# A change to a kernel

A Trainium2 kernel in raw Bass. Each change is traced through the code before it is run; then its result is given, and at the end why.

## The inputs

From the reference program:

~~~python
kernel_name = 'mk_lm_tower_d1_tok_ids768_r4_b79e98'
~~~

The reference program's inputs, by name, type and shape:

~~~text
x: int32 [2, 1024]
L0_tok_link_ids: int32 [8]
L0_tok_wte: float32 [50257, 192]
L0_tok_gamma: float32 [192]
L0_tok_beta: float32 [192]
L0_tok_W_proj: float32 [512, 192]
L0_tok_W_val: float32 [512, 192]
L0_tok_W_out: float32 [192, 512]
L0_tok_value_traces: float32 [8, 64, 64]
L0_attn_W_qkv: float32 [192, 576]
L0_attn_b_qkv: float32 [576]
L0_attn_W_proj: float32 [192, 192]
L0_attn_b_proj: float32 [192]
L0_attn_W_gp: float32 [192, 49]
L0_attn_alpha: float32 []
L0_ffn_phi: float32 [64, 16, 192]
L0_ffn_ln_g: float32 [64, 192]
L0_ffn_ln_b: float32 [64, 192]
L0_ffn_w1: float32 [64, 192, 384]
L0_ffn_b1: float32 [64, 384]
L0_ffn_w2: float32 [64, 384, 192]
L0_ffn_b2: float32 [64, 192]
~~~

## The kernel

This version passes the check below. Parts that the changes do not touch are left out, as marked.

~~~python
from contextlib import ExitStack
import concourse.bass as bass
from concourse import mybir
F32 = mybir.dt.float32
F32R = mybir.dt.float32r
I32 = mybir.dt.int32
ALU = mybir.AluOpType
ACT = mybir.ActivationFunctionType
AX = mybir.AxisListType.X
P = 128
def build(nc, a, out):
    D = a["L0_tok_wte"].shape[1]
    _, _, HD = a["p_wp"].shape
    _, HP, DT = a["p_vt"].shape
    HEADS = 2 * HP
    _, _, G = a["p_wpg"].shape
    G -= D
    _, _, NE = a["p_ln"].shape
    NP = a["p_phi"].shape[2] // NE
    NG, _, W1C, HID = a["p_w1"].shape
    NB, S, _ = out.shape
    NL = a["p_ints"].shape[1] - 2 * NB * S // P - NB
    DB = D - P
    Q = 64
    KT = S // P
    NT = NB * KT
# ... lines 27 to 30 left out
    XC = P + 2 * DB
    NX = NB * (KT + 1)
    W2N = D + G + 1
# ... lines 34 to 50 left out
    with ctx:
        ident = sb("ident", [P, P])
# ... lines 53 to 62 left out
        aw = sb("aw", [P, 4])
# ... lines 64 to 79 left out
        X1H, X1L, qAh, qAl, qB, gD, gL, gP = ([] for _ in range(8))
# ... lines 81 to 84 left out
            for names, tile in ((qAh, "qAh"), (qAl, "qAl"), (qB, "qB"), (gD, "gD"), (gL, "gL"), (gP, "gP")):
# ... lines 86 to 115 left out
        pr = sb("pr", [P, NT, W2N], where=values)
# ... lines 117 to 124 left out
        ones = sb("ones", [P, P], where=front)
# ... lines 126 to 139 left out
        mm_ = sb("mm", [P, HP, D], where=front)
# ... lines 141 to 161 left out
        uP = sb("uP", [P, NB, D], F32R, late)
        gw = sb("gw", [P, NT, P], where=params)
# ... lines 164 to 174 left out
        gm = sb("gm", [P, NT], where=biases)
        gs = sb("gs", [P, NT], where=biases)
# ... lines 177 to 181 left out
        kAh, kAl, kB1, kB2 = (t[:, 0:XC] for t in kv)
# ... lines 183 to 205 left out
        ps = ctx.enter_context(nc.psum_tensor("ps", [P, 8, 512], F32))
        def bank(k, n=1):
            return ps[:, k:k + n, :].rearrange("p k c -> p (k c)")
        names = """in_ids in_tok in_wp in_attn in_mix in_phi barrier v_chain a_chain p_chain x1l_zeroed
              ones_ready half_ready mask_ready cnt_filled cnt_ready front_stats front_rstd xh_ready xT_filled xh_copied xl_ready
              wp_hi setup_filled setup_hi setup_taken beta_ready q_filled q_squared q_normed qw_ready qm_ready gram_done
              cprime_done cc_ready bp_filled bs_ready xm_ready update_done r1_ready traces_done
              update_taken tt_ready mix_done mm_ready xl_ones wn_ready h_filled h_stats h_rstd h_taken x1_ready x1T_filled
              x1h_ready x1l_ready pr_filled pr_taken g_gelu g_shifted g_exp gw_ready gwT_filled gwT_hi gwT_taken
              u_filled u_taken qp_filled qph_taken qpl_taken alpha_exp s_filled gw_filled s_copied z_ready e_ready
# ... lines 216 to 232 left out
        LAG = 4
        def meet(eng, n):
            eng.drain().then_inc(m["barrier"], 1)
# ... lines 236 to 241 stand in the diff
        ON_DVE = [(b, k) for b in range(NB) for k in range(KT) if (b, k) not in ON_POOL]
        def logit_bank(i):
            return 2 * (i % 2) if i < KT else 0
# ... lines 245 to 262 left out
        def half_of(blk):
            b, hf = divmod(blk, S // 512)
            return b, slice(hf * 512, (hf + 1) * 512)
# ... lines 266 to 271 left out
        SETUP = ["beta", "kA", "kB1", "kB2", "nB2", "nB1", "nA", "vA", "vB1", "vB2"]
# ... lines 273 to 283 left out
        def store_half(eng, jj):
            o4 = out.rearrange("b (q k j) d -> b q j k d", k=KT, j=2)
            for i in range(0, NT, 4):
                b, k = divmod(i, KT)
# ... lines 288 to 290 left out
        def _(sp):
            sp.dma_start(ints[:], a["p_ints"]).then_inc(m["in_ids"], 16)
            sp.dma_start(wpT[:], a["p_wp"]).then_inc(m["in_wp"], 16)
            sp.wait_ge(m["front_stats"], 2)
            sp.dma_start(wT[:], a["p_qkv"]).then_inc(m["in_attn"], 16)
            sp.dma_start(wpg[:], a["p_wpg"]).then_inc(m["in_attn"], 16)
            sp.dma_start(wvT[:], a["p_wv"]).then_inc(m["in_mix"], 16)
            sp.dma_start(vt[:], a["p_vt"]).then_inc(m["in_mix"], 16)
# ... lines 299 to 307 stand in the diff
                r = g % RING
                sp.dma_start(w1r[r], a["p_w1"][g]).then_inc(w1_loaded[r], 16)
            def load_w2(g):
                r = g % RING
                sp.dma_start(w2r[r], a["p_w2"][g]).then_inc(w2_loaded[r], 16)
            sp.wait_ge(m["bias_ready"], 1)
            load_w1(0)
            load_w2(0)
            sp.wait_ge(m["pair_done"], PAIRS)
# ... lines 317 to 323 stand in the diff
                sp.wait_ge(m["hid_filled"], g + 1)
                load_w1(g + RING)
                sp.wait_ge(m["y_ready"], g + 1)
                load_w2(g + RING)
            store_half(sp, 0)
            sp.wait_ge(m["stored"], 16 * 2 * NT // 4)
        @block.gpsimd
        def _(pool):
            pc = [0]
            def link(ins):
                pc[0] += 1
                ins.then_inc(m["p_chain"], 1)
                pool.wait_ge(m["p_chain"], pc[0])
            nc.gpsimd.memset(mhalf[:], -0.5)
            nc.gpsimd.memset(ones[:], 1.0).then_inc(m["ones_ready"], 1)
# ... lines 339 to 346 left out
            def front_factors(lo, hi):
                t = slice(lo, hi)
                pool.wait_ge(m["front_stats"], hi)
                link(nc.gpsimd.tensor_tensor(rstd[:, t], ve[:, t], mhalf[:, 0:hi - lo], ALU.pow))
                nc.gpsimd.tensor_tensor(nmr[:, t], nmean[:, t], rstd[:, t], ALU.mult).then_inc(m["front_rstd"], hi - lo)
# ... lines 352 to 371 left out
            for b in range(NB):
                nc.gpsimd.memset(X1L[b][DB:P, 1, :].bitcast(F32), 1.0).then_inc(m["xl_ones"], 1)
            def rsqrt(i, eps):
                link(nc.gpsimd.tensor_scalar(ve[:, i:i + 1], mv[:, i, 1:2], eps, None, ALU.add))
                return nc.gpsimd.tensor_tensor(rstd[:, i:i + 1], ve[:, i:i + 1], mhalf[:, 0:1], ALU.pow)
            def ln_factors(i, eps, done):
                link(rsqrt(i, eps))
                nc.gpsimd.tensor_scalar(nmr[:, i:i + 1], mv[:, i, 0:1], rstd[:, i:i + 1], -1.0,
                                        ALU.mult, ALU.mult).then_inc(done, 1)
# ... lines 381 to 390 stand in the diff
            nc.gpsimd.memset(X2L[DB:P, :, 1, :].bitcast(F32), 0.0).then_inc(m["ones_written"], 1)
            pool.wait_ge(m["ones_written"], 1)
            pool.wait_ge(m["ph_summed"], 1)
            link(nc.gpsimd.tensor_scalar(prs[:], pss[:], 1e-6, None, ALU.add))
# ... lines 395 to 403 left out
            def xs_factors(b, j):
                t = slice(2 * j, 2 * j + 2)
                pool.wait_ge(m["xs_stats"], PAIRS * b + j + 1)
                link(nc.gpsimd.tensor_tensor(xve[:, b, t], xve[:, b, t], mhalf[:, 0:2], ALU.pow))
                nc.gpsimd.tensor_tensor(xnb[:, b, t], xnb[:, b, t], xve[:, b, t], ALU.mult).then_inc(m["xs_rstd"], 1)
            def shift(b, k):
                pool.wait_ge(m["ctop_ready"], b + 1)
                ls_free(pool, b, k)
                nc.gpsimd.tensor_tensor(ls(b, k), ec(b * KT + k), ctop[:], ALU.subtract).then_inc(m["d_shifted"], 1)
# ... lines 413 to 424 left out
                xs_factors(0, j)
            for x in ON_POOL[4:]:
# ... lines 427 to 433 stand in the diff
                nc.gpsimd.tensor_copy(pick[:, g % PB, :].rearrange("p (e r) -> p e r", e=GE),
                                      sel[:, GE * g:GE * (g + 1)].bitcast(F32).unsqueeze(2).broadcast_to([P, GE, NB * NP])
# ... lines 436 to 438 left out
            for g in range(NG):
# ... lines 440 to 445 left out
                rows = slice((g % 2) * GE * NP, (g % 2 + 1) * GE * NP)
                y4 = ys_dram[g].rearrange("(j b s) d -> b j s d", b=NB, s=NP)
                for b in range(NB):
                    nc.gpsimd.dma_start(ys[rows, t % YR, b, :], y4[b]).then_inc(ys_loaded[t % YR], 16)
        @block.tensor
        def _(pe):
# ... lines 452 to 497 left out
            mm(bank(3)[:, 0:1], ones[:], msum[:], start=True, stop=True).then_inc(m["cnt_filled"], 1)
# ... lines 499 to 503 left out
            def tok_T(i):
# ... lines 505 to 509 left out
                nc.tensor.transpose(d[:, P:2 * P], xh[:, i % 3, P:P + 2 * DB], ident[:]).then_inc(m["xT_filled"], 1)
# ... lines 511 to 578 left out
            pe.wait_ge(m["setup_taken"], at["kB2"] + 1)
# ... lines 580 to 586 left out
            pe.wait_ge(m["wn_ready"], NB)
            def mixed(i):
# ... lines 589 to 593 left out
                product(h_bank(i)[:, 0:D], lambda h, n: XH[0:n, h, c], lambda h, n: XL[0:n, h, c],
                        nAh[:], nAl[:], nB1[:], nB2[:]).then_inc(m["h_filled"], 1)
            def x1_T(i):
# ... lines 597 to 600 left out
                nc.tensor.transpose(d[:, 0:P], x1t[:, i % 3, 0:P], ident[:])
                nc.tensor.transpose(d[:, P:2 * P], x1t[:, i % 3, P:P + 2 * DB], ident[:]).then_inc(m["x1T_filled"], 1)
            def value_proj(i):
# ... lines 604 to 606 left out
                if i >= 2:
                    pe.wait_ge(m["pr_taken"], i - 1)
                b, k = divmod(i, KT)
                c = slice(k * P, (k + 1) * P)
                product(bank(5 + i % 2)[:, 0:W2N], lambda h, n: X1H[b][0:n, h, c], lambda h, n: X1L[b][0:n, h, c],
                        vAh, vAl, vB1, vB2).then_inc(m["pr_filled"], 1)
            pe.wait_ge(m["xl_ones"], 1 + NB)
            for s in range(NT + 5):
# ... lines 615 to 620 left out
                if 3 <= s < NT + 3:
                    x1_T(s - 3)
                if s == 3:
# ... lines 624 to 662 stand in the diff
                    pe.wait_ge(m["l_copied"], held[0] + 1)
                for hf in range(2):
                    d = bank(hf)
                    c = slice(hf * 512, (hf + 1) * 512)
                    mm(d, qAh[b][:, n], X1H[b][:, 0, c], start=True, stop=False)
                    mm(d, qAl[b][:, n], X1H[b][:, 0, c], start=False, stop=False)
                    mm(d, qAh[b][:, n], X1L[b][:, 0, c], start=False, stop=False)
                    mm(d, qB[b][:, n], X1H[b][:, 1, c], start=False, stop=False)
                    last = mm(d, qB[b][:, n], X1L[b][:, 1, c], start=False, stop=True)
# ... lines 672 to 676 left out
                for hf in range(2):
                    d = bank(2 + hf)
                    c = slice(hf * 512, (hf + 1) * 512)
                    mm(d, gP[b][:, n], gD[b][:, c], start=True, stop=False)
                    last = mm(d, gP[b][:, n], gL[b][:, c], start=False, stop=True)
                last.then_inc(m["gw_filled"], 1)
            def turn(i):
                pe.wait_ge(m["e_ready"], i + 1)
                if i >= 1:
# ... lines 686 to 691 stand in the diff
                for k in range(KT):
                    last = nc.tensor.transpose(bank(4 + k // 4)[:, (k % 4) * P:(k % 4 + 1) * P],
                                               zz[:, i % 2, k * P:(k + 1) * P], ident[:])
                    if k % 4 == 3:
                        last.then_inc(m["et_filled"], 1)
            def attend(i):
                b, k = divmod(i, KT)
                n = slice(k * P, (k + 1) * P)
# ... lines 700 to 702 left out
                mm(d[:, 256:256 + D], gD[b][:, n], uP[:, b, :], start=True, stop=False)
                mm(d[:, 256:256 + D], gL[b][:, n], uP[:, b, :], start=False, stop=True)
                for k in range(KT):
# ... lines 706 to 709 left out
                    last = mm(d[:, 0:D], et[:, k, :], pr[:, b * KT + k, 1:1 + D], start=(k == 0), stop=(k == KT - 1))
                last.then_inc(m["o_filled"], 1)
            def x2_T(i):
# ... lines 713 to 719 left out
                nc.tensor.transpose(d[:, P:2 * P], x2(i)[:, 1 + P:1 + P + 2 * DB], ident[:]).then_inc(m["x2T_filled"], 1)
# ... lines 721 to 754 left out
            def top_T():
                pe.wait_ge(m["l_copied"], NT)
                pe.wait_ge(m["top_ready"], 2 * (KT - 1))
                for t in range(ST):
                    last = nc.tensor.transpose(bank(t // 4)[:, (t % 4) * P:(t % 4 + 1) * P], top[:, t * P:(t + 1) * P], ident[:])
                last.then_inc(m["top_turned"], 1)
            def top_row():
                pe.wait_ge(m["col_max"], 1)
                pe.wait_ge(m["x2l_ready"], NT)
                for t in range(ST):
                    last = mm(bank(2 + t // 4)[:, (t % 4) * P:(t % 4 + 1) * P], colm[:, t:t + 1].broadcast_to([P, P]), ident[:],
                              start=True, stop=True)
                last.then_inc(m["ctop_filled"], 1)
            def xs_T(b, j):
# ... lines 769 to 771 left out
                for half in range(2):
                    for t in (2 * j, 2 * j + 1):
                        last = nc.tensor.transpose(bank(4 + j)[:, half * 256 + (t % 2) * P:half * 256 + (t % 2 + 1) * P],
                                                   xs[:, t, half * P:(half + 1) * P], ident[:])
                last.then_inc(m["xsT_filled"], 1)
# ... lines 777 to 784 stand in the diff
                    x2_T(KT)
                    x2_T(KT + 1)
                if s >= 1:
# ... lines 788 to 796 left out
            for i in range(KT, NT):
# ... lines 798 to 800 left out
                k, half = divmod(i - KT, 2)
# ... lines 802 to 818 left out
            for j in range(PAIRS):
                for k in range(INNER, KT):
                    last = dispatch(1, k, (j,))
                last.then_inc(m["pair_done"], 1)
                if j >= 2:
# ... lines 824 to 830 stand in the diff
                pe.wait_ge(m["pick_ready"], g + 1)
                mm(bank(0)[:, 0:HID], pick[:, g % PB, :], bhl[:, 0:HID], start=True, stop=False, skip_group_check=True)
# ... lines 833 to 842 left out
            def hidden_T(g):
# ... lines 844 to 846 left out
                for c in range(HC):
                    last = nc.tensor.transpose(bank(1)[:, c * P:(c + 1) * P], hs[:, g % 2, c:HID:HC], ident[:])
# ... lines 849 to 871 left out
            def combine(u):
                t, b = divmod(u, NB)
                pe.wait_ge(m["cT_copied"], u + 1)
                pe.wait_ge(ys_loaded[t % YR], 16 * 2 * NB * (t // YR + 1))
# ... lines 876 to 900 left out
        def _(act):
            sc = nc.scalar
            ac = [0]
            def link(ins):
                ac[0] += 1
                ins.then_inc(m["a_chain"], 1)
                act.wait_ge(m["a_chain"], ac[0])
            def normalise(i):
# ... lines 909 to 915 left out
                sc.activation(xh[:, i % 3, D:D + DB], tok[:, t, P:D], ACT.Identity, bias=nmr[:, i:i + 1],
                              scale=rstd[:, i:i + 1]).then_inc(m["xh_ready"], 1)
# ... lines 918 to 928 left out
            def masked_q(i):
                if i >= 2:
                    act.wait_ge(m["gram_done"], i - 1)
                sc.activation(qm[:, i % 2, :], q_bank(i), ACT.Copy, scale=mask[:, i:i + 1]).then_inc(m["qm_ready"], 1)
# ... lines 933 to 952 left out
            sc.dma_start(ident[:], a["c_ident"]).then_inc(m["in_tok"], 16)
# ... lines 954 to 957 left out
            sc.activation(wpAh[:], wpT[:, 0, :], ACT.Copy, scale=gamA).then_inc(m["wp_hi"], 1)
            sc.activation(wpB1[:], wpT[:, 1, :], ACT.Copy, scale=gamB).then_inc(m["wp_hi"], 1)
            sc.activation(wpB2[0:DB, :], wpT[0:DB, 1, :], ACT.Copy, scale=gamB[0:DB])
            act.wait_ge(m["setup_filled"], 1)
            sc.copy(wpB2[DB:DB + 2, :], setup_bank("beta")[DB:DB + 2, :]).then_inc(m["setup_hi"], 1)
            act.wait_ge(m["mask_ready"], 1)
            sc.copy(xm[:, :, D], mask[:])
# ... lines 965 to 972 left out
            for half, n in enumerate((P, DB)):
                act.wait_ge(m["bp_filled"], half + 1)
                sc.copy(bs[0:n, half, :], bank(half)[0:n, :]).then_inc(m["bs_ready"], 1)
            round_k("kA")
            act.wait_ge(m["update_done"], 1)
            for r in range(2):
                rows = slice(r * DT, (r + 1) * DT)
                last = sc.copy(tt[rows, :, :], bank(5)[rows, :].rearrange("p (t c) -> p t c", t=HP)[:, :, r * DT:(r + 1) * DT])
            last.then_inc(m["update_taken"], 1)
            round_k("kB1")
            act.wait_ge(m["mix_done"], 1)
            last = sc.copy(mm_[:, 0:HP:2, :], bank(2).rearrange("p (t c) -> p t c", t=2)[:, :, 0:D])
            last.then_inc(m["mm_ready"], 1)
# ... lines 986 to 994 stand in the diff
                    sc.copy(X1H[i // KT][:, :, (i % KT) * P:(i % KT + 1) * P], bank(3 + i % 2)[:, 0:2 * P].rearrange("p (h c) -> p h c", h=2)
                            ).then_inc(m["x1h_ready"], 1)
                if 2 <= s < NT + 2:
# ... lines 998 to 1002 left out
                    sc.activation(x1t[:, i % 3, 0:D], d[:, 0:D], ACT.Identity, bias=nmr[:, i:i + 1], scale=rstd[:, i:i + 1])
                    sc.activation(x1t[:, i % 3, D:D + DB], d[:, P:D], ACT.Identity, bias=nmr[:, i:i + 1],
                                  scale=rstd[:, i:i + 1]).then_inc(m["x1_ready"], 1)
                if s >= 6:
# ... lines 1007 to 1031 stand in the diff
                if s == 6:
                    act.wait_ge(m["ph_scaled"], 1)
                    sc.copy(phAh[:], phT[:, 0, :])
                    sc.copy(phB[:], phT[:, 1, :]).then_inc(m["ph_hi"], 1)
            def biased_scores(i):
# ... lines 1037 to 1039 left out
                sc.activation(scs[:], bank(0, 2), ACT.Identity, bias=pr[:, i, 0:1]).then_inc(m["s_copied"], 1)
            def exps(i):
                act.wait_ge(m["norm_ready"], i + 1)
                sc.activation(zz[:, i % 2, :], zz[:, i % 2, :], ACT.Exp, bias=nmx[:, i:i + 1],
                              accum_out=rsum[:, i:i + 1]).then_inc(m["e_ready"], 1)
            def turn(i):
# ... lines 1046 to 1048 left out
                sc.copy(et[:, 0:KT // 2, :].rearrange("p k c -> p (k c)"), bank(4)).then_inc(m["et_copied_a"], 1)
            def x2_tile(i):
# ... lines 1051 to 1053 left out
                def part(lo, n, at):
                    return sc.activation(x2(i)[:, at:at + n], res[:, i, lo:lo + n], ACT.Identity, bias=nmr[:, i:i + 1],
                                         scale=rstd[:, i:i + 1])
                part(0, D, 1)
                part(P, DB, 1 + D).then_inc(m["x2_ready"], 1)
            def x2_hi(i):
# ... lines 1060 to 1062 left out
                sc.copy(X2H[:, i % 2, :, :], bank(x2T_bank(i))[:, 0:2 * P].rearrange("p (h c) -> p h c", h=2)
                        ).then_inc(m["x2h_ready"], 1)
            def c_exps(i):
                act.wait_ge(m["lmax_ready"], i + 1)
                shifted(act, *divmod(i, KT))
                sc.activation(ec(i), ec(i), ACT.Exp, bias=nmC[:, i:i + 1],
                              accum_out=rsC[:, i:i + 1]).then_inc(m["c_exp"], 1)
            def d_exps(b, k):
                shifted(act, b, k)
                sc.activation(ls(b, k), ls(b, k), ACT.Exp).then_inc(m["d_exp"], 1)
            def windows(ap):
                return bass.AP(ap.tensor, ap.offset, ap=[list(ap.ap[0]), [DB, 2], [1, P]])
            def xs_norm(b, j):
# ... lines 1076 to 1078 left out
                for q in (2 * j, 2 * j + 1):
                    last = sc.activation(xs[:, q, :].rearrange("p (h c) -> p h c", h=2),
                                         windows(slot_sums(b, j)[:, q % 2, 1:1 + D]), ACT.Identity,
                                         bias=xnb[:, b, q:q + 1], scale=xve[:, b, q:q + 1])
                last.then_inc(m["xs_norm"], 1)
# ... lines 1084 to 1089 stand in the diff
                if s == NT - 1:
                    d_exps(0, 0)
                    d_exps(0, 1)
# ... lines 1093 to 1127 left out
            sc.copy(ctop[:], bank(2, 2)).then_inc(m["ctop_ready"], 1)
# ... lines 1129 to 1131 left out
                    xs_norm(0, k)
            c_exps(KT - 1)
            for k in range(KT // 2):
# ... lines 1135 to 1141 stand in the diff
                act.wait_ge(m["hid_filled"], g + 1)
                if g >= 2:
                    act.wait_ge(m["hT_filled"], g - 1)
                sc.activation(hs[:, g % 2, :], bank(0)[:, 0:HID], ACT.Gelu).then_inc(m["hid_gelu"], 1)
            def c_turn(u):
# ... lines 1147 to 1149 left out
                sc.copy(ct[:, u % 2].rearrange("p k c -> p (k c)"), bank(3, 2)).then_inc(m["cT_copied"], 1)
# ... lines 1151 to 1161 left out
        def _(dve):
            v = nc.vector
            vc = [0]
            def link(ins):
                vc[0] += 1
                ins.then_inc(m["v_chain"], 1)
                dve.wait_ge(m["v_chain"], vc[0])
            def bc(ap, shape):
                return ap.broadcast_to(shape)
            def f(ap):
                return ap.bitcast(F32)
# ... lines 1173 to 1180 left out
            v.tensor_reduce(msum[:], mask[:], AX, ALU.add).then_inc(m["mask_ready"], 1)
# ... lines 1182 to 1203 left out
            def stats(i):
# ... lines 1205 to 1208 left out
                v.tensor_scalar(ve[:, i:i + 1], mv[:, i, 1:2], 1e-5, None, ALU.add).then_inc(m["front_stats"], 1)
# ... lines 1210 to 1224 left out
            v.tensor_scalar(cnt[:, 3:4], cnt[:, 1:2], TRACE_LR, None, ALU.mult).then_inc(m["cnt_ready"], 1)
            def lo_parts(i):
# ... lines 1227 to 1231 left out
                ins = v.tensor_tensor(XL[0:DB, 1, lo:lo + P], d[0:DB, P:2 * P], f(XH[0:DB, 1, lo:lo + P]), ALU.subtract)
# ... lines 1233 to 1240 left out
            def norms(i):
                dve.wait_ge(m["q_squared"], i + 1)
                v.tensor_reduce(ss[:, i, :], sq[:, i % 2, :].rearrange("p (h c) -> p h c", h=HEADS), AX,
                                ALU.add).then_inc(m["q_normed"], 1)
# ... lines 1245 to 1247 left out
            def erase_q(i):
# ... lines 1249 to 1251 left out
                v.tensor_tensor(qw[:, i % 2, :].rearrange("p (h c) -> p h c", h=HEADS),
                                q_bank(i).rearrange("p (h c) -> p h c", h=HEADS),
                                bc(fac[:, i, :].unsqueeze(2), [P, HEADS, DT]), ALU.mult).then_inc(m["qw_ready"], 1)
            dve.wait_ge(m["xl_ones"], 1)
            dve.wait_ge(m["cnt_ready"], 1)
            for s in range(NT + 4):
                if 2 <= s < NT + 2:
                    lo_parts(s - 2)
                if s == NT + 2:
                    dve.wait_ge(m["cprime_done"], NT)
                    v.tensor_scalar(cc[:, 0, :], bank(5)[:, 0:D], gamA, cnt[:, 3:4], ALU.mult, ALU.mult)
                    v.tensor_scalar(cc[0:DB + 1, 1, :], bank(5)[0:DB + 1, 256:256 + D], gamR[0:DB + 1], cnt[0:DB + 1, 3:4],
                                    ALU.mult, ALU.mult).then_inc(m["cc_ready"], 1)
# ... lines 1265 to 1271 left out
                if s == NT:
                    v.tensor_copy(wpT[DB:DB + 1, 1, :], beta_row[0:1]).then_inc(m["setup_taken"], 1)
                    for r in range(2):
                        rows = slice(r * DT, (r + 1) * DT)
                        v.tensor_scalar(eyeP[rows, :], ident[rows, rows], TRACE_DECAY, None, ALU.mult)
            dve.wait_ge(m["gram_done"], NT)
            v.scalar_tensor_tensor(r1[:], bank(4)[:, 0:HP * DT].rearrange("p (t c) -> p t c", t=HP), cnt[:, 2:3],
                                   bc(eyeP[:].unsqueeze(1), [P, HP, DT]), ALU.mult, ALU.add).then_inc(m["r1_ready"], 1)
# ... lines 1280 to 1285 left out
            v.tensor_tensor(tt[0:DT], traces(0)[0:DT], tt[0:DT], ALU.add)
            v.tensor_tensor(tt[DT:P], traces(1)[DT:P], tt[DT:P], ALU.add).then_inc(m["tt_ready"], 1)
            round_k("kB1")
            dve.wait_ge(m["mix_done"], 2)
            v.tensor_copy(mm_[:, 1:HP:2, :], bank(3).rearrange("p (t c) -> p t c", t=2)[:, :, 0:D]).then_inc(m["mm_ready"], 1)
# ... lines 1291 to 1300 stand in the diff
                    c = slice(k * P, (k + 1) * P)
                    dve.wait_ge(m["x1h_ready"], i + 1)
                    d = bank(3 + i % 2)
                    v.tensor_tensor(X1L[b][:, 0, c], d[:, 0:P], f(X1H[b][:, 0, c]), ALU.subtract)
                    v.tensor_tensor(X1L[b][0:DB, 1, c], d[0:DB, P:2 * P], f(X1H[b][0:DB, 1, c]), ALU.subtract
                                    ).then_inc(m["x1l_ready"], 1)
                if s < NT:
                    i = s
                    dve.wait_ge(m["h_filled"], i + 1)
# ... lines 1310 to 1320 stand in the diff
                dve.wait_ge(m["qph_taken"], j + 1)
                if c0:
                    v.tensor_tensor(qB[b][DB:P, n], bank(4 + j % 4)[DB:P, :], f(qB[b][DB:P, n]), ALU.subtract
# ... lines 1324 to 1358 stand in the diff
                if s in (4, 5):
                    if s == 4:
                        dve.wait_ge(m["ph_rsqrt"], 1)
                    w = phT[:, s - 4, :].rearrange("d (n p) -> d n p", p=NP)
                    last = v.tensor_tensor(w, w, bc(prs[:, s - 4, :].unsqueeze(1), [P, NE, NP]), ALU.mult)
                    if s == 5:
                        last.then_inc(m["ph_scaled"], 1)
                if s == 6:
                    dve.wait_ge(m["in_phi"], 16 * 4)
                    v.tensor_copy(sel[:], self_[:])
                    link(v.tensor_copy(bhl[:], bdup[:]))
                    v.tensor_tensor(bhl[NE:P, :], bdup[NE:P, :], f(bhl[NE:P, :]), ALU.subtract).then_inc(m["bias_ready"], 1)
                if s == 7:
                    dve.wait_ge(m["ph_hi"], 1)
                    v.tensor_tensor(phAl[:], phT[:, 0, :], f(phAh[:]), ALU.subtract)
                if s == 8:
                    v.tensor_tensor(phB[DB:P, :], phT[DB:P, 1, :], f(phB[DB:P, :]), ALU.subtract).then_inc(m["ph_ready"], 1)
            def z_tile(i):
# ... lines 1377 to 1380 left out
                v.tensor_tensor_reduce(zz[:, i % 2, :], scs[:], bank(2, 2), 1.0, LOWEST, ALU.mult, ALU.max,
                                       zmx[:, i:i + 1]).then_inc(m["z_ready"], 1)
                dve.wait_ge(m["z_ready"], i + 1)
                v.tensor_scalar(nmx[:, i:i + 1], zmx[:, i:i + 1], -1.0, None, ALU.mult).then_inc(m["norm_ready"], 1)
# ... lines 1385 to 1393 left out
            def finish(i):
# ... lines 1395 to 1397 left out
                v.scalar_tensor_tensor(res[:, i, :], d[:, 0:D], cn[:, i:i + 1], res[:, i, :], ALU.mult,
                                       ALU.add).then_inc(m["o_taken"], 1)
# ... lines 1400 to 1402 left out
            def x2_lo(i):
# ... lines 1404 to 1409 left out
                v.tensor_tensor(X2L[:, i % 2, 0, :], d[:, 0:P], f(X2H[:, i % 2, 0, :]), ALU.subtract)
                v.tensor_tensor(X2L[0:DB, i % 2, 1, :], d[0:DB, P:2 * P], f(X2H[0:DB, i % 2, 1, :]), ALU.subtract
                                ).then_inc(m["x2l_ready"], 1)
            def l_take(i):
                dve.wait_ge(m["l_filled"], i + 1)
                v.tensor_tensor_reduce(ec(i), bank(logit_bank(i), 2), bc(zero[:], [P, NS]), 1.0, LOWEST, ALU.add,
                                       ALU.max, mxC[:, i:i + 1]).then_inc(m["l_copied"], 1)
                dve.wait_ge(m["l_copied"], i + 1)
                v.tensor_scalar(nmC[:, i:i + 1], mxC[:, i:i + 1], -1.0, None, ALU.mult).then_inc(m["lmax_ready"], 1)
            def l_top(i):
                b, k = divmod(i, KT)
# ... lines 1421 to 1430 left out
            def shift(b, k):
                dve.wait_ge(m["ctop_ready"], b + 1)
                ls_free(dve, b, k)
# ... lines 1434 to 1439 stand in the diff
                if s == NT:
                    x2_lo(KT)
# ... lines 1442 to 1460 left out
            def xs_stats(b, j):
                t = slice(2 * j, 2 * j + 2)
# ... lines 1463 to 1475 left out
            def xsT_tiles(b, j):
# ... lines 1477 to 1481 left out
                link(v.tensor_tensor(dst, src, bc(lnT[:, 0:2, e].unsqueeze(3), shape), ALU.mult))
                v.tensor_tensor(dst, dst, bc(lnT[:, 2:4, e].unsqueeze(3), shape), ALU.add).then_inc(m["xsT_ready"], 1)
# ... lines 1484 to 1490 left out
            v.tensor_reduce(colm[:], bank(0, 2).rearrange("p (t c) -> p t c", c=P), AX, ALU.max).then_inc(m["col_max"], 1)
# ... lines 1492 to 1502 left out
            for j in range(PAIRS):
                xs_stats(1, j)
# ... lines 1505 to 1511 stand in the diff
                    dve.wait_ge(m["y_filled"], g - 1)
                v.tensor_copy(hT[:, g % 2].rearrange("p c r -> p (c r)"), bank(1)[:, 0:HC * P]).then_inc(m["hT_ready"], 1)
# ... lines 1514 to 1518 left out
            def add_up(u):
                t, b = divmod(u, NB)
                for k in range(KT):
# ... lines 1522 to 1525 left out
                    v.scalar_tensor_tensor(res[:, i, :], bank(5 + q % 3)[:, 0:D], riC[:, i:i + 1], res[:, i, :],
                                           ALU.mult, ALU.add).then_inc(m["yp_taken"], 1)
            for s in range(NG + LAG):
# ... lines 1529 to 1531 left out
                if s == 1:
                    dve.wait_ge(m["c_exp"], NT)
                    v.reciprocal(riC[:], rsC[:])
# ... lines 1535 to 1625 left out
~~~

## The check

Each version is built for the chip and then run in the instruction-level simulator with its race detector on. The run must end, and the outputs must be finite and agree with the reference within bounds. A version can fail by a data race, a semaphore race, a deadlock, NaN or inf, wrong values, a read of memory that it has not written, or a refusal by the build. The simulator fills memory that was never written with NaN and refuses most reads of bytes that still belong to an earlier tile.

## Change 1, to the kernel above

~~~diff
--- before.py
+++ after.py
@@ -236,6 +236,10 @@
             eng.wait_ge(m["barrier"], ENGINES * n)
         block = ctx.enter_context(nc.Block())
         INNER = KT - 3
+        QPS = 2 * S // 512
+        GTS = KT // 4
+        def gwT_bank(j):
+            return bank(j if j < GTS else 4 + j - GTS)
         PER_PASS = 2
         FIRST_PASS = KT + 1
         ON_POOL = [(0, 2), (0, 3), (0, 6), (0, 7), (1, 6), (1, 7)]
@@ -299,9 +303,10 @@
             sp.dma_start(woT[:], a["p_wo"]).then_inc(m["in_mix"], 16)
             sp.dma_start(wpn[:], a["p_wpn"]).then_inc(m["in_mix"], 16)
             sp.dma_start(aw[:, 0:1], a["L0_attn_alpha"].broadcast_to([P, 1])).then_inc(m["in_mix"], 16)
-            meet(sp, 1)
+            sp.wait_ge(m["h_filled"], 1)
             sp.dma_start(phT[:], a["p_phi"]).then_inc(m["in_phi"], 16)
             sp.dma_start(lnT[:], a["p_ln"]).then_inc(m["in_phi"], 16)
+            sp.wait_ge(m["pr_filled"], NT)
             sp.dma_start(self_[:], a["c_sel"]).then_inc(m["in_phi"], 16)
             sp.dma_start(bdup[:], a["p_bias"]).then_inc(m["in_phi"], 16)
             def load_w1(g):
@@ -317,7 +322,7 @@
             for g in (1, 2):
                 load_w1(g)
                 load_w2(g)
-            meet(sp, 2)
+            meet(sp, 1)
             load_w1(3)
             load_w2(3)
             for g in range(NG - RING):
@@ -381,10 +386,10 @@
             for i in range(NT):
                 pool.wait_ge(m["h_stats"], i + 1)
                 ln_factors(i, 1e-5, m["h_rstd"])
-            meet(pool, 1)
             nc.gpsimd.memset(gw[:], 0.0).then_inc(m["half_ready"], 1)
-            pool.wait_ge(m["qp_filled"], 2 * (NT * P // 512))
+            pool.wait_ge(m["half_ready"], 1)
             for b in range(NB):
+                pool.wait_ge(m["qp_filled"], QPS * (b + 1))
                 nc.gpsimd.memset(X1L[b][DB:P, 1, :].bitcast(F32), 0.0).then_inc(m["x1l_zeroed"], 1)
             pool.wait_ge(m["x1l_zeroed"], NB)
             link(nc.gpsimd.memset(x2a[:, :, 0:1], 1.0))
@@ -427,7 +432,7 @@
                 shift(*x)
             for j in range(PAIRS):
                 xs_factors(1, j)
-            meet(pool, 2)
+            meet(pool, 1)
             def choose(g):
                 if g >= PB:
                     pool.wait_ge(m["y_filled"], g - PB + 1)
@@ -624,39 +629,48 @@
                     prepare("vB2", at["vA"] + 1)
                 if 5 <= s:
                     value_proj(s - 5)
-            meet(pe, 1)
-            j = 0
-            for blk in range(NT * P // 512):
-                for c0, w in ((0, slice(0, P)), (1, slice(P, P + 2 * DB))):
-                    if j >= 4:
-                        pe.wait_ge(m["qpl_taken"], j - 3)
-                    d = bank(4 + j % 4)
-                    b, n = half_of(blk)
-                    mm(d, kAh[:, w], X1H[b][:, 0, n], start=True, stop=False)
-                    mm(d, kAl[:, w], X1H[b][:, 0, n], start=False, stop=False)
-                    mm(d, kAh[:, w], X1L[b][:, 0, n], start=False, stop=False)
-                    mm(d, kB1[:, w], X1H[b][:, 1, n], start=False, stop=False)
-                    mm(d, kB2[:, w], X1L[b][0:DB + 2, 1, n], start=False, stop=True).then_inc(m["qp_filled"], 1)
-                    j += 1
-            pe.wait_ge(m["gw_ready"], 1)
-            for j in range(NT // 4):
+            def query(j):
+                blk, c0 = divmod(j, 2)
+                w = slice(P, XC) if c0 else slice(0, P)
+                if j >= 4:
+                    pe.wait_ge(m["qpl_taken"], j - 3)
+                elif j >= 1:
+                    pe.wait_ge(m["pr_taken"], min(NT, NT - 2 + j))
+                d = bank(4 + j % 4)
+                b, n = half_of(blk)
+                mm(d, kAh[:, w], X1H[b][:, 0, n], start=True, stop=False)
+                mm(d, kAl[:, w], X1H[b][:, 0, n], start=False, stop=False)
+                mm(d, kAh[:, w], X1L[b][:, 0, n], start=False, stop=False)
+                mm(d, kB1[:, w], X1H[b][:, 1, n], start=False, stop=False)
+                mm(d, kB2[:, w], X1L[b][0:DB + 2, 1, n], start=False, stop=True).then_inc(m["qp_filled"], 1)
+            def gw_T(j):
+                b, r = divmod(j, GTS)
+                pe.wait_ge(m["gw_ready"], b + 1)
+                if b:
+                    pe.wait_ge(m["qpl_taken"], 2 * QPS - 3 + r)
                 for q in range(4):
-                    last = nc.tensor.transpose(bank(j)[:, q * P:(q + 1) * P], gw[:, 4 * j + q, :], ident[:])
+                    last = nc.tensor.transpose(gwT_bank(j)[:, q * P:(q + 1) * P], gw[:, 4 * j + q, :], ident[:])
                 last.then_inc(m["gwT_filled"], 1)
-            def beside_scores():
-                for b in range(NB):
-                    d = bank(6 + b)[:, 0:D]
-                    for k in range(KT):
-                        i = b * KT + k
-                        last = mm(d, gw[:, i, :], pr[:, i, 1:1 + D], start=(k == 0), stop=(k == KT - 1))
-                    last.then_inc(m["u_filled"], 1)
-            pe.wait_ge(m["in_phi"], 16 * 4)
-            pe.wait_ge(m["qpl_taken"], 8)
-            pe.wait_ge(m["gwT_taken"], NT // 4)
-            pe.wait_ge(m["x1l_zeroed"], NB)
+            def sums(b):
+                pe.wait_ge(m["qpl_taken"], 2 * QPS)
+                d = bank(6 + b)[:, 0:D]
+                for k in range(KT):
+                    i = b * KT + k
+                    last = mm(d, gw[:, i, :], pr[:, i, 1:1 + D], start=(k == 0), stop=(k == KT - 1))
+                last.then_inc(m["u_filled"], 1)
+            for j in range(2 * QPS - 2):
+                query(j)
+            for j in range(GTS):
+                gw_T(j)
+            for j in range(2 * QPS - 2, 2 * QPS):
+                query(j)
             def scores(i, held):
                 b, k = divmod(i, KT)
                 n = slice(k * P, (k + 1) * P)
+                if k == 0:
+                    pe.wait_ge(m["qpl_taken"], QPS * (b + 1))
+                    pe.wait_ge(m["gwT_taken"], GTS * (b + 1))
+                    pe.wait_ge(m["x1l_zeroed"], b + 1)
                 if i >= 1:
                     pe.wait_ge(m["s_copied"], i)
                 if held:
@@ -686,6 +700,7 @@
                     pe.wait_ge(m["et_copied_a"], i)
                     pe.wait_ge(m["et_copied_v"], i)
                 else:
+                    pe.wait_ge(m["gwT_taken"], NB * GTS)
                     pe.wait_ge(m["u_taken"], NB)
                 if i >= KT:
                     pe.wait_ge(m["x2l_ready"], min(KT, PER_PASS * (i - KT + 1)))
@@ -777,8 +792,11 @@
             for s in range(NT + 1):
                 if s < NT:
                     scores(s, pass_tiles(s - 1))
-                if s == 0:
-                    beside_scores()
+                if s == 1:
+                    sums(0)
+                    for j in range(GTS, NB * GTS):
+                        gw_T(j)
+                    sums(1)
                 if s >= 1:
                     turn(s - 1)
                 if s == NT:
@@ -824,7 +842,7 @@
                     xs_T(1, j - 2)
             xs_T(1, PAIRS - 2)
             xs_T(1, PAIRS - 1)
-            meet(pe, 2)
+            meet(pe, 1)
             def hidden_bias(g):
                 if g >= 1:
                     pe.wait_ge(m["hid_gelu"], g)
@@ -986,9 +1004,30 @@
             round_k("kB2")
             for name in SETUP[4:7]:
                 round_n(name)
+            sc.activation(aw[:, 1:2], ones[:, 0:1], ACT.Gelu)
+            def gelu_groups(b):
+                logit = pr[:, b * KT:(b + 1) * KT, 1 + D:W2N]
+                sc.activation(logit, logit, ACT.Gelu).then_inc(m["g_gelu"], 1)
+            def exp_groups(b):
+                logit = pr[:, b * KT:(b + 1) * KT, 1 + D:W2N]
+                act.wait_ge(m["g_shifted"], b + 1)
+                sc.activation(logit, logit, ACT.Exp).then_inc(m["g_exp"], 1)
+            def query_hi(j):
+                blk, c0 = divmod(j, 2)
+                act.wait_ge(m["qp_filled"], j + 1)
+                b, n = half_of(blk)
+                sc.copy((qB if c0 else qAh)[b][:, n], bank(4 + j % 4)).then_inc(m["qph_taken"], 1)
+            def gw_hi(j):
+                act.wait_ge(m["gwT_filled"], j + 1)
+                b, c = half_of(j)
+                sc.copy(gP[b][0:DB, c], gwT_bank(j)[0:DB, :])
+                sc.copy(gD[b][:, c], gwT_bank(j)).then_inc(m["gwT_hi"], 1)
             for s in range(NT + 6):
                 if s in (1, 2, 4):
                     round_v({1: "vA", 2: "vB1", 4: "vB2"}[s])
+                if s == KT + 6:
+                    act.wait_ge(m["pr_taken"], KT)
+                    gelu_groups(0)
                 if 4 <= s < NT + 4:
                     i = s - 4
                     act.wait_ge(m["x1T_filled"], i + 1)
@@ -1007,25 +1046,21 @@
                     i = s - 6
                     act.wait_ge(m["pr_filled"], i + 1)
                     sc.copy(pr[:, i, :], bank(5 + i % 2)[:, 0:W2N]).then_inc(m["pr_taken"], 1)
-            meet(act, 1)
-            logit = pr[:, :, 1 + D:W2N]
-            sc.activation(logit, logit, ACT.Gelu).then_inc(m["g_gelu"], 1)
-            for j in range(2 * (NT * P // 512)):
-                blk, c0 = divmod(j, 2)
-                act.wait_ge(m["qp_filled"], j + 1)
-                b, n = half_of(blk)
-                sc.copy((qB if c0 else qAh)[b][:, n], bank(4 + j % 4)).then_inc(m["qph_taken"], 1)
-                if j == 1:
-                    act.wait_ge(m["g_shifted"], 1)
-                    sc.activation(logit, logit, ACT.Exp).then_inc(m["g_exp"], 1)
-                    sc.activation(aw[:, 1:2], aw[:, 0:1], ACT.Exp, scale=-1.0).then_inc(m["alpha_exp"], 1)
-            for j in range(NT // 4):
-                act.wait_ge(m["gwT_filled"], j + 1)
-                b, c = half_of(j)
-                sc.copy(gP[b][0:DB, c], bank(j)[0:DB, :])
-                sc.copy(gD[b][:, c], bank(j)).then_inc(m["gwT_hi"], 1)
+            act.wait_ge(m["pr_taken"], NT)
+            gelu_groups(1)
+            exp_groups(0)
+            sc.activation(aw[:, 1:2], aw[:, 0:1], ACT.Exp, scale=-1.0).then_inc(m["alpha_exp"], 1)
+            for j in range(QPS):
+                query_hi(j)
+            exp_groups(1)
+            for j in range(QPS, 2 * QPS - 2):
+                query_hi(j)
+            for j in range(GTS):
+                gw_hi(j)
+            for j in range(2 * QPS - 2, 2 * QPS):
+                query_hi(j)
             def phi_parts(s):
-                if s == 1:
+                if s == 2:
                     act.wait_ge(m["in_phi"], 16 * 4)
                     act.wait_ge(m["u_filled"], NB)
                     sc.activation(phsq, phT[:], ACT.Square).then_inc(m["ph_squared"], 1)
@@ -1084,6 +1119,9 @@
             for s in range(NT + 1):
                 if s < NT:
                     biased_scores(s)
+                if s == 1:
+                    for j in range(GTS, NB * GTS):
+                        gw_hi(j)
                 if s >= 1:
                     turn(s - 1)
                 phi_parts(s)
@@ -1135,7 +1173,7 @@
                 c_exps(KT + k)
             for j in range(PAIRS):
                 xs_norm(1, j)
-            meet(act, 2)
+            meet(act, 1)
             for k in range(KT // 2, KT):
                 c_exps(KT + k)
             def gelus(g):
@@ -1291,10 +1329,29 @@
             round_k("kB2")
             for name in SETUP[4:7]:
                 round_n(name)
+            def logits_of(b):
+                t = slice(b * KT, (b + 1) * KT)
+                return t, pr[:, t, 1 + D:W2N]
+            def shift_groups(b):
+                t, logit = logits_of(b)
+                dve.wait_ge(m["g_gelu"], b + 1)
+                link(v.tensor_reduce(gm[:, t], logit, AX, ALU.max))
+                v.tensor_tensor(logit, logit, bc(gm[:, t].unsqueeze(2), [P, KT, G]), ALU.subtract).then_inc(m["g_shifted"], 1)
+            def norm_groups(b):
+                t, logit = logits_of(b)
+                dve.wait_ge(m["g_exp"], b + 1)
+                link(v.tensor_reduce(gs[:, t], logit, AX, ALU.add))
+                link(v.reciprocal(gs[:, t], gs[:, t]))
+                dve.wait_ge(m["half_ready"], 1)
+                v.tensor_tensor(gw[:, t, 0:G], logit, bc(gs[:, t].unsqueeze(2), [P, KT, G]), ALU.mult)
+                v.tensor_tensor(gw[:, t, DB:DB + G], logit, bc(gs[:, t].unsqueeze(2), [P, KT, G]), ALU.mult
+                                ).then_inc(m["gw_ready"], 1)
             dve.wait_ge(m["xl_ones"], 1 + NB)
             for s in range(NT + 4):
                 if s in (1, 2, 4):
                     round_v({1: "vA", 2: "vB1", 4: "vB2"}[s])
+                if s == KT + 7:
+                    shift_groups(0)
                 if s >= 4:
                     i = s - 4
                     b, k = divmod(i, KT)
@@ -1310,11 +1367,6 @@
                     link(v.bn_stats(st6[:, i, :], h_bank(i)[:, 0:D]))
                     v.tensor_tensor(res[:, i, :], h_bank(i)[:, 0:D], bproj, ALU.add).then_inc(m["h_taken"], 1)
                     v.bn_aggr(mv[:, i, :], st6[:, i, :]).then_inc(m["h_stats"], 1)
-            meet(dve, 1)
-            logit = pr[:, :, 1 + D:W2N]
-            dve.wait_ge(m["g_gelu"], 1)
-            link(v.tensor_reduce(gm[:], logit, AX, ALU.max))
-            v.tensor_tensor(logit, logit, bc(gm[:].unsqueeze(2), [P, NT, G]), ALU.subtract).then_inc(m["g_shifted"], 1)
             def q_lo(j):
                 blk, c0 = divmod(j, 2)
                 b, n = half_of(blk)
@@ -1324,35 +1376,37 @@
                                     ).then_inc(m["qpl_taken"], 1)
                 else:
                     v.tensor_tensor(qAl[b][:, n], bank(4 + j % 4), f(qAh[b][:, n]), ALU.subtract).then_inc(m["qpl_taken"], 1)
+            def gw_lo(j):
+                b, c = half_of(j)
+                d = gwT_bank(j)
+                dve.wait_ge(m["gwT_hi"], j + 1)
+                v.tensor_tensor(gL[b][:, c], d, f(gD[b][:, c]), ALU.subtract)
+                v.tensor_tensor(gP[b][DB:P, c], d[DB:P, :], f(gD[b][DB:P, c]), ALU.subtract).then_inc(m["gwT_taken"], 1)
+            norm_groups(0)
             for j in range(2):
                 q_lo(j)
-            dve.wait_ge(m["g_exp"], 1)
-            link(v.tensor_reduce(gs[:], logit, AX, ALU.add))
-            link(v.reciprocal(gs[:], gs[:]))
-            dve.wait_ge(m["half_ready"], 1)
-            v.tensor_tensor(gw[:, :, 0:G], logit, bc(gs[:].unsqueeze(2), [P, NT, G]), ALU.mult)
-            v.tensor_tensor(gw[:, :, DB:DB + G], logit, bc(gs[:].unsqueeze(2), [P, NT, G]), ALU.mult).then_inc(m["gw_ready"], 1)
+            shift_groups(1)
+            for j in range(2, QPS):
+                q_lo(j)
+            norm_groups(1)
+            for j in range(QPS, 2 * QPS - 2):
+                q_lo(j)
+            for j in range(GTS):
+                gw_lo(j)
+            for j in range(2 * QPS - 2, 2 * QPS):
+                q_lo(j)
             dve.wait_ge(m["alpha_exp"], 1)
             link(v.tensor_scalar(aw[:, 2:3], aw[:, 1:2], 1.0, None, ALU.add))
             link(v.reciprocal(aw[:, 2:3], aw[:, 2:3]))
             link(v.tensor_tensor(aw[:, 3:4], aw[:, 1:2], aw[:, 2:3], ALU.mult))
-            for j in range(2, 2 * (NT * P // 512)):
-                q_lo(j)
-            for j in range(NT // 4):
-                b, c = half_of(j)
-                d = bank(j)
-                dve.wait_ge(m["gwT_hi"], j + 1)
-                v.tensor_tensor(gL[b][:, c], d, f(gD[b][:, c]), ALU.subtract)
-                v.tensor_tensor(gP[b][DB:P, c], d[DB:P, :], f(gD[b][DB:P, c]), ALU.subtract).then_inc(m["gwT_taken"], 1)
+            def u_take(b):
+                d = bank(6 + b)[:, 0:D]
+                dve.wait_ge(m["u_filled"], b + 1)
+                link(v.tensor_scalar(uP[:, b, :], d, aw[:, 2:3], None, ALU.mult))
+                v.scalar_tensor_tensor(uP[DB:P, b, :], d[DB:P, :], aw[DB:P, 2:3], f(uP[DB:P, b, :]), ALU.mult,
+                                       ALU.subtract).then_inc(m["u_taken"], 1)
             def beside(s):
-                if s == 0:
-                    for b in range(NB):
-                        d = bank(6 + b)[:, 0:D]
-                        dve.wait_ge(m["u_filled"], b + 1)
-                        link(v.tensor_scalar(uP[:, b, :], d, aw[:, 2:3], None, ALU.mult))
-                        v.scalar_tensor_tensor(uP[DB:P, b, :], d[DB:P, :], aw[DB:P, 2:3], f(uP[DB:P, b, :]), ALU.mult,
-                                               ALU.subtract).then_inc(m["u_taken"], 1)
-                if s == 2:
+                if s == 3:
                     dve.wait_ge(m["ph_squared"], 1)
                     v.tensor_reduce(pss[:], phsq.rearrange("d c (n p) -> d c p n", p=NP), AX, ALU.add
                                     ).then_inc(m["ph_summed"], 1)
@@ -1434,6 +1488,11 @@
                 v.tensor_tensor(ls(b, k), ec(b * KT + k), ctop[:], ALU.subtract).then_inc(m["d_shifted_v"], 1)
             v.memset(zero[:], 0.0)
             for s in range(NT + 1):
+                if s == 1:
+                    u_take(0)
+                    for j in range(GTS, NB * GTS):
+                        gw_lo(j)
+                    u_take(1)
                 if s >= 1:
                     weight(s - 1)
                     turn(s - 1)
@@ -1505,7 +1564,7 @@
                 if j >= 1:
                     xsT_tiles(1, j - 1)
             xsT_tiles(1, PAIRS - 1)
-            meet(dve, 2)
+            meet(dve, 1)
             def h_turn(g):
                 dve.wait_ge(m["hT_filled"], g + 1)
                 if g >= 2:
~~~

### Trace

1. Hunks in order.
- Constants: QPS, GTS and `gwT_bank` (banks 0, 1, 4, 5).
- sp: barrier 1 becomes `h_filled >= 1` before phT/lnT and `pr_filled >= NT` before self_/bdup; the later barrier is renumbered 1.
- pool: barrier 1 goes, gw is memset and half_ready waited, and X1L[b] is zeroed per batch; later barrier renumbered.
- pe: `query`, `gw_T` and `sums` replace straight loops; waits move into `scores(k == 0)` and `turn(0)`; sums and two gw_T go to s == 1; later barrier renumbered.
- act: Gelu warm-up from `ones`; gelu/exp per batch; query_hi and gw_hi reordered; phi at s == 2; gw_hi for j >= GTS at s == 1; later barrier renumbered.
- dve: shift/norm per batch, shift_groups(0) inside the x1 loop; gw_lo split; u_take at s == 1; phsq reduce at s == 3; later barrier renumbered.

2. bank() has 512 columns, scores use two banks for S, and `half_of` uses S // 512. The two-bank score covers S = 1024, so KT = 8. The literal banks `6 + b` fit NB = 2, NT = 16. Then QPS = 4 and GTS = 2, giving 8 queries and 4 transposed gw groups. The old count 2*(16*128//512) = 8 agrees with 2*QPS.

3. Barrier numbering. All of sp, pool, pe, act and dve now call `meet(.., 1)` once. Each adds 1 and waits ENGINES*1. No engine retains a second call in the printed diff. The count is consistent.

4. Can the x1 loops deadlock? act at s = 14 waits `pr_taken >= 8`; its own copy i = 7 ran at s = 13, so it passes. dve at s = 15 waits `g_gelu >= 1`. To reach it, act needs x1T_filled 10 and pr_filled 8, both from pe s = 12. Those need h_taken, x1l_ready and stats from dve iterations at or below 14, already issued. No cycle follows.

5. pr in place. gelu_groups(0) touches pr[:, 0:8]; act copies of i >= 8 touch other columns. gelu_groups(1) follows `pr_taken >= 16`. shift waits g_gelu b+1, exp waits g_shifted b+1, norm waits g_exp b+1. Each counter has one incrementing engine. The reduce before each subtract and the reciprocal are linked. The logit chain is closed by semaphores.

6. PSUM reuse by queries. query(0) writes bank 4, last held by x1_T(15). value_proj(15) reads X1L of tile 15, and its wait stands in left-out lines 604 to 606; the read of the same data needs that wait in the passing version too. query(1), bank 5, waits pr_taken 15, and i = 14 was in bank 5. query(2) waits 16, and i = 15 was in bank 6. Bank 7 is not used by value_proj; any setup rounding there precedes x1h/x1l increments in both queues, and the h reads there finished before x1_ready 16, which x1_T(15) must have. Banks are free each time.

7. The order after the loops.
- pe: q0..q5, gw_T 0, 1, q6, q7.
- act: gelu 1, exp 0, hi 0..3, exp 1, hi 4, 5, gw_hi 0, 1, hi 6, 7.
- dve: norm 0, lo 0, 1, shift 1, lo 2, 3, norm 1, lo 4, 5, gw_lo 0, 1, lo 6, 7.
- exp 1 waits g_shifted 2, which needs lo 0, 1 and g_gelu 2; both come earlier in act's order.
- norm 1 then receives g_exp 2.
- gw_T(0) needs gw_ready 1 from norm 0, which needs half_ready from pool after h_stats 16. All three queues advance.

8. gwT banks 0 and 1 against the h banks. gw_ready 1 comes from dve after its whole loop, so its h reads are finished. act's h reads finished before x1_ready 16, which x1_T(15) must have. scores(0) rewrites banks 0, 1 after `gwT_taken >= 2`, which gw_lo raises after gwT_hi. Closed.

9. X1L zeroing. qp_filled 4 means j = 0..3, blocks 0 and 1, b = 0. The query needs rows DB:DB+2 as ones and pool zeroes them only then; value projections precede on pe. MATMULs complete in program order per the Trainium skill's TensorE page, so the count covers them too. scores(0) waits x1l_zeroed 1, scores(8) waits 2.

10. Trip s = 1. pe runs scores(1), then sums(0) after qpl_taken 8: bank 6 last held j = 6. gw_T(2) waits qpl_taken 5 (bank 4, j = 4) and gw_T(3) waits 6 (bank 5, j = 5). sums(1) takes bank 7, last j = 7. Each sum is one group alone in its bank. The PSUM page's first_mm rule is therefore respected.

11. Consumers at s = 1. act issues biased_scores(1), gw_hi(2), gw_hi(3), then turn(0). dve issues u_take(0), gw_lo(2), gw_lo(3), u_take(1), then weight(0). pe's scores(1) depends only on tile 0's copies and z, from s = 0. turn(0) on pe then waits gwT_taken 4 and u_taken 2 before writing banks 4, 5. No engine waits for something behind itself.

12. act's s = 2 waits in_phi 64 and u_filled 2; the second increment follows every gw read on pe. dve reduces at s = 3, pool's root follows, dve scales at s = 4 and s = 5 and act splits at s = 6. The order holds. The removed pe wait on in_phi has act and dve waits for the real readers.

13. Does the lost barrier expose shared bytes? gw has `where=params`, gm/gs `where=biases`, ones `where=front`. The gw memset now follows only h_stats 16. gm[:, 0:8] is written at dve s = 15, just before the last `bproj` read. phT arrives after h_filled 1, perhaps beside the warm-up read of ones. The region bases and the homes of bproj, phT and the v weights are left out, so overlap is neither shown nor excluded.

14. Remaining operands. The warm-up writes aw column 1, which only act's later Exp overwrites before `alpha_exp`; the DMA writes column 0. ones was written before pe's count matmul, long upstream of act. All Gelu/Exp operands of the change are SBUF fp32 and legal. pool touches no PSUM.

15. Weighing. Every printed wait count and bank reuse closes, and no cycle appears. The riskiest visible access is query(1) and query(2) over the pr banks, closed by `pe.wait_ge(m["pr_taken"], min(NT, NT - 2 + j))`. The remaining risk is an unseen overlay behind the removed barrier. The forecast is a pass.

Verdict before the run: it passes the check (chance of passing: 68 in 100).

### Result

The version passed the check. It also gave the right result on a Trainium2 chip.

## Why change 1 passed

A near version failed with a data race:

~~~text
PsumBankConflict: PSUM bank conflict (core 0): Activation READ(ps) and the earlier PE WRITE(ps) both use PSUM bank 5, partitions 0-31, and nothing orders them: the earlier instruction is PE instruction #537 and engine Activation is only synchronized with PE instructions through #522.
Prior Instruction I-1382 :  PE Matmult out=[dt.float32@ps_set+2560:[[4096, 128], [1, 512]]] in=[dt.float32r@X1L0_set+1024:[[2048, 66], [1, 512]], dt.float32r@kvB2_set+128:[[498, 66], [1, 128]]] start_tensor_calc=False stop_tensor_calc=True tile_size=(128, 128) tile_position=(0, 0)  update:S[qp_filled]++1
[cut]
~~~

From that version to this one:

~~~diff
--- before.py
+++ after.py
@@ -388,4 +388,5 @@
                 ln_factors(i, 1e-5, m["h_rstd"])
             nc.gpsimd.memset(gw[:], 0.0).then_inc(m["half_ready"], 1)
+            pool.wait_ge(m["half_ready"], 1)
             for b in range(NB):
                 pool.wait_ge(m["qp_filled"], QPS * (b + 1))
@@ -634,4 +635,6 @@
                 if j >= 4:
                     pe.wait_ge(m["qpl_taken"], j - 3)
+                elif j >= 1:
+                    pe.wait_ge(m["pr_taken"], min(NT, NT - 2 + j))
                 d = bank(4 + j % 4)
                 b, n = half_of(blk)
~~~

The removed barrier used to hold every engine until the x1 loop was over. Without it, the query matmuls can reach banks that `value_proj` still owns. `value_proj(i)` writes `bank(5 + i % 2)` and Activation copies that bank into `pr`. Tile 14 sits in bank 5 and tile 15 in bank 6, while `query(j)` writes `bank(4 + j % 4)`.

The near version lacked `pe.wait_ge(m["pr_taken"], min(NT, NT - 2 + j))`. Its message names a PE write of bank 5 that reads X1L0 from +1024 (half 1, block 0) and kvB2 from +128. That is the last matmul of `query(1)`, PE #537. Activation was synchronized with PE only through #522. The Activation read is likely `sc.copy(pr[:, i, :], bank(5 + i % 2)[:, 0:W2N])` for tile 14, since the message does not name the statement.

In the passing version `query(1)` waits for 15 copies. `query(2)` and `query(3)` wait for 16, and later queries wait on `qpl_taken`.

The rule behind the message is that two engines must be ordered on a PSUM bank and quadrant they share. It comes from the message and from the Trainium skill's PSUM page, which gives bank × quadrant as the unit to guard with a semaphore. In the earlier passing kernel `meet(pe, 1)` and `meet(act, 1)` gave that order.

The trace in hindsight. The forecast was right. Step 6 covers the kind of conflict that the message names: `query(1)` waits for 15 because tile 14 held bank 5, and `query(2)` waits for 16 because tile 15 held bank 6. Steps 6 and 8 rest partly on left-out waits, those before `value_proj` and `x1_T`, and both also on the unprinted body of `h_bank`. Step 11 places z at s = 0 although the end of that loop is not printed. Step 13 left open whether regions overlap once the barrier is gone. The pass settles that doubt for the checker's run, and the chip run gave the right result.

To carry over. When an all-engine barrier between two phases is removed, list the last reader of each PSUM bank in the old phase and check that the first writer in the new phase is ordered after that reader, directly or through other waits.
